# A change to a kernel

A Trainium2 kernel in raw Bass. Each change is traced through the code before it is run; then its result is given, and at the end why.

## The inputs

From the reference program:

~~~python
kernel_name = 'mk_conv_seq_d1_conv_nchw512_015edc'
_drawn_inputs = setup_inputs
def setup_inputs(seed: int = 0):
    np.random.seed(seed)
    _w = jnp.asarray
    def _rec_inputs():
        import jax
        import jax.numpy as jnp
        _gk = jax.random.key(seed)
        x = -9.26e-05 + 0.9999 * jax.random.normal(jax.random.fold_in(_gk, 1), (8, 512, 96, 96), jnp.float32)
        return x
    x = _rec_inputs()
    def _L0_conv_setup():
        import jax, jax.numpy as jnp
        import numpy as np
        N, C, H, W = (8, 512, 96, 96)
        CQK = C // 8
        NEG = -1e+30
        key = jax.random.key(seed)
        ks = jax.random.split(key, 8)
        s = 0.02
        return {'x': jax.random.normal(ks[0], (N, C, H, W), dtype=jnp.float32), 'wq': jax.random.normal(ks[1], (CQK, C), dtype=jnp.float32) * s, 'bq': jax.random.normal(ks[2], (CQK,), dtype=jnp.float32) * s, 'wk': jax.random.normal(ks[3], (CQK, C), dtype=jnp.float32) * s, 'bk': jax.random.normal(ks[4], (CQK,), dtype=jnp.float32) * s, 'wv': jax.random.normal(ks[5], (C, C), dtype=jnp.float32) * s, 'bv': jax.random.normal(ks[6], (C,), dtype=jnp.float32) * s, 'gamma': jnp.float32(0.5)}
    _L0_conv_all = _L0_conv_setup()
    _L0_conv_in = {k: v for k, v in _L0_conv_all.items() if k in ('wq', 'bq', 'wk', 'bk', 'wv', 'bv', 'gamma', )}
    del _L0_conv_all
    return {
        "x": x,
        "L0_conv_wq": _L0_conv_in["wq"],
        "L0_conv_bq": _L0_conv_in["bq"],
        "L0_conv_wk": _L0_conv_in["wk"],
        "L0_conv_bk": _L0_conv_in["bk"],
        "L0_conv_wv": _L0_conv_in["wv"],
        "L0_conv_bv": _L0_conv_in["bv"],
        "L0_conv_gamma": _L0_conv_in["gamma"],
    }
def setup_inputs(seed=0):
    import zlib
    import numpy as np
    out = dict(_drawn_inputs(seed))
    spreads = {}
    factors = {'L0_conv_bq': 8.0, 'L0_conv_bk': 8.0, 'L0_conv_bv': 5.513}
    for name, (base, spread) in spreads.items():
        noise = np.random.default_rng([zlib.crc32(name.encode()), seed]).standard_normal(out[name].shape)
        drawn = base * np.exp(spread * noise) if base else spread * noise
        out[name] = jnp.asarray(drawn.astype(out[name].dtype))
    for name, factor in factors.items():
        out[name] = (out[name] * factor).astype(out[name].dtype)
    return out
~~~

## The kernel

This version passes the check below. Parts that the changes do not touch are left out, as marked.

~~~python
from contextlib import ExitStack
import concourse.bass as bass
from concourse import mybir
F32 = mybir.dt.float32
F32R = mybir.dt.float32r
F16 = mybir.dt.float16
BF16 = mybir.dt.bfloat16
U32 = mybir.dt.uint32
ALU = mybir.AluOpType
ACT = mybir.ActivationFunctionType
AX = mybir.AxisListType
P = 128
N, C, H, W = 8, 512, 96, 96
CQ = C // 8
S = 96
CH = C // P
L = 4
BL = L * S
NB = S // L
PX = H * W
XR = 4
CP = XR * 4
NP = P // CP
PS = NB // NP
KEPT = 2
POOL_CH = 2
SPILT = CH - KEPT
NEG = -1e30
P_SCALE = 4096.0
X_SCALE = 4096.0
TINY = 2.0 ** -100
EXPONENT = 0x7F800000
def walk(eng, step, tail):
    for t in range(XR):
        step(t, t)
    with eng.Fori(1, NB // XR) as j:
        for u in range(XR):
            step(j * XR + u, XR + u)
    for t in range(NB, NB + tail):
        step(t, t)
def loop(eng, step, unroll):
    with eng.Fori(0, NB // unroll) as j:
        for u in range(unroll):
            step(j * unroll + u, u, j)
def inside(k):
    return 0 <= k < NB
def criss_cross(nc, x, wqkT, bqk, wvT, bv, gamma, out):
    ctx = ExitStack()
    with ctx:
        def sb(name, shape, dt):
            return ctx.enter_context(nc.sbuf_tensor(name, shape, dt))
        def sem(name):
            return ctx.enter_context(nc.semaphore(name))
        row_exp_dram = nc.dram_tensor("row_exp_dram", (S, NB, BL), F32, kind="Internal").ap()
        spill_dram = nc.dram_tensor("spill_dram", (SPILT, P, PX), F32, kind="Internal").ap()
        x_rows = x.rearrange("n (c p) (b l) w -> n b p c (l w)", p=P, l=L)
        out_rows = out.rearrange("n (c p) (b l) w -> n b p c (l w)", p=P, l=L)
        x_cols = x.rearrange("n (g c) y w -> n g y c w", c=CP)
        wv_hi = sb("wv_hi", [P, CH, C], F32R)
        wv_lo = sb("wv_lo", [P, CH, C], F32R)
        wqk_hi = sb("wqk_hi", [P, CH, P], F32R)
        wqk_lo = sb("wqk_lo", [P, CH, P], F32R)
        ident = sb("ident", [P, P], F32)
        ident_bf = sb("ident_bf", [S, S], BF16)
        neg_diag = sb("neg_diag", [S, L, S], BF16)
        bqk_sb = sb("bqk_sb", [P, 1], F32)
        gamma_sb = sb("gamma_sb", [P, 1], F32)
        bv_sb = sb("bv_sb", [P, CH], F32)
        gbv = sb("gbv", [P, CH], F32)
        x_ring = sb("x_ring", [P, XR, CH * BL], F32)
        x_amax = sb("x_amax", [P, NB], F32)
        scale_sb = sb("scale_sb", [P, 8], F32)
        amax1, amax_all, x_scale, x_unscale, power = (scale_sb[:, i:i + 1] for i in range(5))
        neg_max = sb("neg_max", [S, 2, L], F32)
        exp_sum = sb("exp_sum", [S, 2, L], F32)
        nmax = sb("nmax", [S, 2 * S], F32)
        esum = sb("esum", [S, 2 * S], F32)
        row_nmax, col_nmax = nmax[:, 0:S], nmax[:, S:2 * S]
        row_sum, col_sum = esum[:, 0:S], esum[:, S:2 * S]
        row_factor = sb("row_factor", [S, S], F32)
        col_factor = sb("col_factor", [S, S], F32)
        weight = sb("weight", [S, 2, BL], F32)
        kept = sb("kept", [P, KEPT, PX], F32)
        qk_all = kept[:, 0, :]
        col_exp = kept[0:S, 1, :]
        LOWER = 2 * PX * 2 // 4
        UPPER = 2 * S * P * 2 // 4
        area = sb("area", [P, LOWER + UPPER], F32)
        AREA = nc.lookup_mloc(area).addr
        def part(at, name, shape, dt, parts=P):
            return nc.alloc_sbuf_tensor_at(name, [parts, *shape], dt, offset=AREA + 4 * at)
        HALF = CH * BL
        xr_hi = [part(i * HALF, f"xr_hi{i}", [CH, BL], F32R) for i in range(2)]
        xr_lo = [part((2 + i) * HALF, f"xr_lo{i}", [CH, BL], F32R) for i in range(2)]
        at = 4 * HALF
        row_exp = [part(at + i * BL, f"row_exp{i}", [L, S], F32, S) for i in range(4)]
        av = part(at, "av", [CH, BL], F32)
        at += 4 * BL
        qk = [part(at + i * BL, f"qk{i}", [BL], F32) for i in range(2)]
        k_low = [part(at + (2 + i) * BL, f"k_low{i}", [BL], F32, CQ) for i in range(2)]
        spill_in = [part(at + i * SPILT * BL, f"spill_in{i}", [SPILT, BL], F32) for i in range(2)]
# ... lines 102 to 117 left out
        row_exp_in = [part(at + i * BL, f"row_exp_in{i}", [BL], F32, S) for i in range(2)]
        at += 2 * BL
        roww_hi = [part(at + i * BL // 2, f"roww_hi{i}", [BL], F16, S) for i in range(2)]
        at += BL
        roww_lo = [part(at + i * BL // 2, f"roww_lo{i}", [BL], F16, S) for i in range(2)]
        at += BL
        assert at <= LOWER + UPPER
        bank = [ctx.enter_context(nc.psum_tensor(f"bank{i}", [P, 512], F32)) for i in range(8)]
        qk_ps = [bank[0][:, 0:BL], bank[1][:, 0:BL]]
        e_ps = [bank[2][0:S, 0:BL], bank[3][0:S, 0:BL]]
        stat_ps = bank[4][0:S, 0:2 * S]
        factor_ps = bank[5][0:S, 0:S]
        colw_ps = [bank[6][0:S, 0:BL], bank[7][0:S, 0:BL]]
        col_ps = [bank[i][:, 0:BL] for i in range(4)]
        xt_ps = [bank[4][0:S, :], bank[5][0:S, :]]
        roww_ps = bank[6][0:S, 0:BL]
        row_ps = [bank[0][:, 0:BL], bank[1][:, 0:BL]]
        v_ps = [bank[2][:, 0:BL], bank[3][:, 0:BL]]
        SEED = 1
        s_const = sem("const_loaded")
        s_gamma = sem("gamma_loaded")
        s_id0 = sem("ident_cleared")
# ... lines 140 to 146 left out
        s_xlo2 = sem("xr_lo_second_ready")
        s_amax = sem("x_amax_ready")
        s_qk = sem("qk_projected")
        s_qkev = sem("qk_evacuated")
        s_big = sem("qk_kept")
        s_colqk = sem("qk_column_ready")
        s_klow = sem("k_low_ready")
        s_e = sem("energy_ready")
        s_nmax = sem("neg_max_ready")
        s_exp = sem("exp_ready")
        s_stat = sem("stats_kept")
        s_passed = sem("waits_passed")
        s_mkept = sem("neg_max_kept")
        s_rstore = [sem(f"row_exp_stored{i}") for i in range(XR)]
# ... lines 161 to 192 left out
        AMAX_AT, SCALE_AT, MAX_AT, COL_FACTOR_AT, CHAIN = 1, 6, 10, 16, 17
        XPI = 2 * NB + CH * NP
        LPS = XPI // XR
        def x_loaded(eng, n, first, b, k):
            eng.wait_ge(s_xin[k % XR], 16 * (n * LPS + first // XR + (b - k % XR) // XR + 1)
                        if isinstance(b, int) else (n * LPS + first // XR + 1) * 16 + (b - k % XR) * (16 // XR))
        def slot_stored(eng, sems, n, b, k):
            eng.wait_ge(sems[k % XR], 16 * SEED + n * (16 * NB // XR) + (b - k % XR) * (16 // XR))
        def all_stored(eng, sems, n):
            for s in sems:
                eng.wait_ge(s, 16 * SEED + n * (16 * NB // XR))
        def alone(eng):
            eng.sem_inc(s_passed, 1)
        block = ctx.enter_context(nc.Block())
        @block.sync
        def _(sp):
# ... lines 209 to 218 left out
            def load_rows(n, b, k):
                sp.dma_start(x_ring[:, k % XR, :].rearrange("p (c n) -> p c n", c=CH),
                             x_rows[n, b]).then_inc(s_xin[k % XR], 16)
            def load_cols(n, i, k):
                sp.dma_start(x_ring[0:S, k % XR, :].rearrange("p (c n) -> p c n", c=CP),
                             x_cols[n, i]).then_inc(s_xin[k % XR], 16)
            def image(n, more):
                def rows_step(t, k):
                    if k >= XR:
                        sp.wait_ge(s_xlo, n * NB + t - (XR - 1))
                        sp.wait_ge(s_xlo2, n * NB + t - (XR - 1))
                        sp.wait_ge(s_amax, n * NB + t - (XR - 1))
                        if inside(k):
                            load_rows(n, t, k)
                        else:
                            load_cols(n, t - NB, k)
                    if inside(k - 4):
                        sp.wait_ge(s_exp, n * (2 * NB) + t - 3)
                        sp.dma_start(row_exp_dram[:, t - 4, :],
                                     row_exp[k % 4][:, :, :].rearrange("p l n -> p (l n)")).then_inc(s_rstore[k % 4], 16)
                walk(sp, rows_step, 4)
                for g in range(CH):
# ... lines 241 to 281 left out
            with sp.Fori(0, N - 1) as n:
                image(n, True)
            image(N - 1, False)
            all_stored(sp, s_store, N)
        @block.gpsimd
        def _(pool):
            pool.memset(ident[:, :], 0.0).then_inc(s_id0, 1)
            pool.memset(ident_bf[:, :], 0.0).then_inc(s_id0, 1)
            pool.memset(neg_diag[:, :, :], 0.0).then_inc(s_id0, 1)
            pool.wait_ge(s_id0, 3)
            pool.affine_select(out=ident[:, :], in_=ident[:, :], compare_op=ALU.not_equal, fill=1.0, base=0,
                               pattern=[[-1, P]], channel_multiplier=1).then_inc(s_id, 1)
            pool.affine_select(out=ident_bf[:, :], in_=ident_bf[:, :], compare_op=ALU.not_equal, fill=1.0, base=0,
                               pattern=[[-1, S]], channel_multiplier=1).then_inc(s_id, 1)
            pool.affine_select(out=neg_diag[:, :, :], in_=neg_diag[:, :, :], compare_op=ALU.not_equal, fill=NEG,
                               base=0, pattern=[[0, L], [-1, S]], channel_multiplier=1).then_inc(s_id, 1)
            with pool.Fori(0, N) as n:
                def rows_step(t, k):
                    if inside(k):
                        x_loaded(pool, n, 0, t, k)
                        pool.wait_ge(s_xhi, n * NB + t + 1)
                        pool.tensor_tensor(xr_lo[k % 2][:, 0:POOL_CH, :].rearrange("p c n -> p (c n)"),
                                           x_ring[:, k % XR, 0:POOL_CH * BL],
                                           xr_hi[k % 2][:, 0:POOL_CH, :].rearrange("p c n -> p (c n)").bitcast(F32),
                                           ALU.subtract).then_inc(s_xlo, 1)
                    if inside(k - 1):
                        pool.wait_ge(s_qkev, n * NB + t)
                        alone(pool)
                        pool.tensor_copy(qk_all[:, bass.ds((t - 1) * BL, BL)], qk[(k - 1) % 2][:, :]).then_inc(s_big, 1)
                walk(pool, rows_step, 1)
                pool.wait_ge(s_dve, n * CHAIN + AMAX_AT)
                alone(pool)
                pool.partition_all_reduce(amax_all, amax1, P, bass.bass_isa.ReduceOp.max).then_inc(s_sall, 1)
                qk_by_col = qk_all.rearrange("p (y x) -> p x y", x=S)
                pool.wait_ge(s_big, (n + 1) * NB)
                alone(pool)
                def cols_step(t, k, j):
                    pool.wait_ge(s_e, n * (2 * NB) + NB + t - 1)
                    alone(pool)
                    pool.tensor_copy(qk[k % 2][:, :].rearrange("p (l y) -> p l y", l=L),
                                     qk_by_col[:, bass.ds(t * L, L), :]).then_inc(s_colqk, 1)
                loop(pool, cols_step, XR)
                pool.wait_ge(s_colf, n + 1)
                col_exp3 = col_exp.rearrange("p (x y) -> p x y", y=S)
                def colw_step(t, k):
                    if k >= 2:
                        pool.wait_ge(s_cwT, n * NB + t - 1)
                    pool.tensor_tensor(weight[:, k % 2, :].rearrange("p (l n) -> p l n", l=L),
                                       col_exp3[:, bass.ds(t * L, L), :],
                                       col_factor[:, bass.ds(t * L, L)].unsqueeze(2).to_broadcast([S, L, S]),
                                       ALU.mult).then_inc(s_cw, 1)
                walk(pool, colw_step, 0)
                pool.wait_ge(s_dve, (n + 1) * CHAIN)
                def out_step(t, k):
                    if inside(k):
# ... lines 337 to 341 left out
                        pool.tensor_tensor(weight[:, k % 2, :].rearrange("p (l n) -> p l n", l=L),
                                           row_exp_in[k % 2][:, :].rearrange("p (l n) -> p l n", l=L),
                                           row_factor[:, bass.ds(t * L, L)].unsqueeze(2).to_broadcast([S, L, S]),
                                           ALU.mult).then_inc(s_rw, 1)
                    if inside(k - 2):
                        for c in range(CH):
                            pool.wait_ge(s_avhi, n * (CH * NB) + (t - 2) * CH + c + 1)
                            pool.tensor_tensor(av_lo[k % 2][:, c, :], av[:, c, :],
                                               av_hi[k % 2][:, c, :].bitcast(F32), ALU.subtract).then_inc(s_avlo, 1)
                walk(pool, out_step, 2)
        @block.scalar
        def _(act):
            act.wait_ge(s_gamma, 16)
            act.wait_ge(s_const, 64)
            wv_in = x_ring[:, 0:2, :].rearrange("p s n -> p (s n)")[:, 0:CH * C].rearrange("p (c n) -> p c n", c=CH)
            wqk_in = x_ring[:, 2, 0:CH * P].rearrange("p (c n) -> p c n", c=CH)
            act.activation(wv_hi[:, :, :], wv_in, ACT.Copy, scale=gamma_sb[:, 0:1]).then_inc(s_whi, 1)
            act.activation(wqk_hi[:, :, :], wqk_in, ACT.Copy).then_inc(s_whi, 1)
            with act.Fori(0, N) as n:
                def exps(t, k, first, dest):
                    act.wait_ge(s_nmax, n * (2 * NB) + first + t + 1)
                    for r in range(L):
                        last = act.activation(dest[:, r, :], e_ps[k % 2][:, r * S:(r + 1) * S], ACT.Exp,
                                              bias=neg_max[:, k % 2, r:r + 1], accum_out=exp_sum[:, k % 2, r:r + 1])
                    last.then_inc(s_exp, 1)
                def rows_step(t, k):
                    if inside(k):
                        x_loaded(act, n, 0, t, k)
                        if k >= 2:
                            act.wait_ge(s_qk, n * NB + t - 1)
                        act.activation(xr_hi[k % 2][:, :, :].rearrange("p c n -> p (c n)"), x_ring[:, k % XR, :],
                                       ACT.Copy).then_inc(s_xhi, 1)
                    if inside(k - 1):
                        act.wait_ge(s_qk, n * NB + t)
                        if k - 1 >= 2:
                            act.wait_ge(s_big, n * NB + t - 2)
                            act.wait_ge(s_e, n * (2 * NB) + t - 2)
                        act.activation(qk[(k - 1) % 2][:, :], qk_ps[(k - 1) % 2], ACT.Identity,
                                       bias=bqk_sb[:, 0:1]).then_inc(s_qkev, 1)
                    if inside(k - 2):
                        if k - 2 >= 4:
                            slot_stored(act, s_rstore, n, t - 2, k - 2)
                        if k - 2 >= 2:
                            act.wait_ge(s_stat, n * (2 * NB) + t - 3)
                        exps(t - 2, k, 0, row_exp[(k - 2) % 4][:, :, :])
                walk(act, rows_step, 2)
                col_exp3 = col_exp.rearrange("p (x y) -> p x y", y=S)
                def split_piece(g, i, k):
                    x_loaded(act, n, NB + g * NP, i, k)
                    act.activation(xc_hi[:, :, bass.ds(i * CP, CP)].rearrange("p x c -> p c x"),
                                   x_ring[0:S, k % XR, :].rearrange("p (c n) -> p c n", c=CP), ACT.Copy,
                                   scale=x_scale[0:S, :]).then_inc(s_xchi, 1)
                act.wait_ge(s_dve, n * CHAIN + SCALE_AT)
                def cols_step(t, k, j):
                    if k % PS == 0:
                        split_piece(0, j * XR + k // PS, k // PS)
                    act.wait_ge(s_stat, n * (2 * NB) + NB + t - 1)
                    exps(t, k, NB, col_exp3[:, bass.ds(t * L, L), :])
                loop(act, cols_step, PS * XR)
                act.wait_ge(s_dve, n * CHAIN + MAX_AT)
                act.activation(row_nmax, row_nmax, ACT.Exp).then_inc(s_fexp, 1)
                act.activation(row_factor[:, :], row_factor[:, :], ACT.Exp).then_inc(s_fexp, 1)
                all_stored(act, s_rstore, n + 1)
                def colw_step(t, k):
                    act.wait_ge(s_cwT, n * NB + t + 1)
                    act.activation(colw_hi[:, bass.ds(t * L, L), :],
                                   colw_ps[k % 2].rearrange("p (l n) -> p l n", l=L), ACT.Copy).then_inc(s_cwhi, 1)
                walk(act, colw_step, 0)
                for g in range(CH):
                    if g >= KEPT:
                        act.wait_ge(s_spill[g - KEPT], n * 16 + 16)
                    kept_by_col = kept[:, g % KEPT, :].rearrange("p (y x) -> p x y", x=S)
                    with act.Fori(0, NB // 4) as j:
                        for u in (0, 2):
                            act.wait_ge(s_col, SEED + n * (CH * NB) + g * NB + j * 4 + u + 1)
                            act.activation(kept_by_col[:, bass.ds(j * (4 * L) + u * L, L), :],
                                           col_ps[u].rearrange("p (l n) -> p l n", l=L), ACT.Copy,
                                           scale=x_unscale).then_inc(s_evA, 1)
# ... lines 420 to 423 left out
                def out_step(t, k):
# ... lines 425 to 431 left out
                    for r in range(4):
# ... lines 433 to 436 left out
                        if inside(k - 1):
# ... lines 438 to 440 left out
                            act.activation(av_hi[(k - 1) % 2][:, r, :], av[:, r, :], ACT.Copy).then_inc(s_avhi, 1)
                walk(act, out_step, 1)
        @block.vector
        def _(dve):
            wv_in = x_ring[:, 0:2, :].rearrange("p s n -> p (s n)")[:, 0:CH * C].rearrange("p (c n) -> p c n", c=CH)
            wqk_in = x_ring[:, 2, 0:CH * P].rearrange("p (c n) -> p c n", c=CH)
            dve.wait_ge(s_const, 64)
            dve.wait_ge(s_gamma, 16)
# ... lines 449 to 453 left out
                                     op1=ALU.subtract).then_inc(s_wlo, 1)
            dve.tensor_tensor(wqk_lo[:, :, :], wqk_in, wqk_hi[:, :, :].bitcast(F32), ALU.subtract).then_inc(s_wlo, 1)
            with dve.Fori(0, N) as n:
                def lower_k(t, k, first):
                    if k >= 2 or first:
                        dve.wait_ge(s_e, n * (2 * NB) + first + t - 1)
                    dve.tensor_copy(k_low[k % 2][:, :], qk[k % 2][CQ:2 * CQ, :]).then_inc(s_klow, 1)
                def line_max(b, k):
                    dve.wait_ge(s_e, n * (2 * NB) + b + 1)
                    if k >= 2:
                        dve.wait_ge(s_exp, n * (2 * NB) + b - 1)
                    dve.tensor_reduce(neg_max[:, k % 2, :], e_ps[k % 2].rearrange("p (l n) -> p l n", l=L), AX.X,
                                      ALU.max, negate=True).then_inc(s_nmax, 1)
                    dve.wait_ge(s_nmax, n * (2 * NB) + b + 1)
                    dve.tensor_copy(nmax[:, bass.ds(b * L, L)], neg_max[:, k % 2, :]).then_inc(s_mkept, 1)
                def line_sum(b, k):
                    dve.wait_ge(s_exp, n * (2 * NB) + b + 1)
                    dve.tensor_copy(esum[:, bass.ds(b * L, L)], exp_sum[:, k % 2, :]).then_inc(s_stat, 1)
                def rows_step(t, k):
                    if inside(k):
                        x_loaded(dve, n, 0, t, k)
                        dve.tensor_reduce(x_amax[:, bass.ds(t, 1)], x_ring[:, k % XR, :], AX.X, ALU.max,
                                          apply_absolute_value=True).then_inc(s_amax, 1)
                        dve.wait_ge(s_xhi, n * NB + t + 1)
                        dve.tensor_tensor(xr_lo[k % 2][:, POOL_CH:CH, :].rearrange("p c n -> p (c n)"),
                                          x_ring[:, k % XR, POOL_CH * BL:CH * BL],
                                          xr_hi[k % 2][:, POOL_CH:CH, :].rearrange("p c n -> p (c n)").bitcast(F32),
                                          ALU.subtract).then_inc(s_xlo2, 1)
                    if inside(k - 1):
                        dve.wait_ge(s_qkev, n * NB + t)
                        lower_k(t - 1, k - 1, 0)
                    if inside(k - 2):
                        line_max(t - 2, k - 2)
                    if inside(k - 3):
                        line_sum(t - 3, k - 3)
                walk(dve, rows_step, 1)
                done = [0]
                def chain(ins):
                    done[0] += 1
                    ins.then_inc(s_dve, 1)
                    dve.wait_ge(s_dve, n * CHAIN + done[0])
                dve.wait_ge(s_amax, (n + 1) * NB)
                chain(dve.tensor_reduce(amax1, x_amax[:, :], AX.X, ALU.max))
                assert done[0] == AMAX_AT
                dve.wait_ge(s_sall, n + 1)
                chain(dve.tensor_scalar(amax_all, amax_all, TINY, None, ALU.max))
                chain(dve.tensor_scalar(power.bitcast(U32), amax_all.bitcast(U32), EXPONENT, None, ALU.bitwise_and))
                chain(dve.tensor_scalar(x_scale.bitcast(U32), amax_all.bitcast(U32), EXPONENT, EXPONENT,
# ... lines 502 to 505 left out
                def split_piece(g, i, k):
                    dve.wait_ge(s_xchi, n * (CH * NP) + g * NP + i + 1)
                    cols = xc_lo[:, :, bass.ds(i * CP, CP)], xc_hi[:, :, bass.ds(i * CP, CP)]
                    lo, hi = (v.rearrange("p x c -> p c x") for v in cols)
                    dve.scalar_tensor_tensor(out=lo, in0=x_ring[0:S, k % XR, :].rearrange("p (c n) -> p c n", c=CP),
                                             scalar=x_scale[0:S, :], in1=hi, op0=ALU.mult,
                                             op1=ALU.subtract).then_inc(s_xclo, 1)
                def cols_step(t, k, j):
                    dve.wait_ge(s_colqk, n * NB + t + 1)
                    lower_k(t, k, NB)
                    line_max(NB + t - 1, 4 + k - 1)
                    line_sum(NB + t - 2, 4 + k - 2)
                    if k % PS == 0:
                        split_piece(0, j * XR + k // PS, k // PS)
                alone(dve)
                loop(dve, cols_step, PS * XR)
                line_max(2 * NB - 1, 2 * NB - 1)
                line_sum(2 * NB - 2, 2 * NB - 2)
                line_sum(2 * NB - 1, 2 * NB - 1)
                dve.wait_ge(s_mkept, (n + 1) * (2 * NB))
                dve.wait_ge(s_stat, (n + 1) * (2 * NB))
                dve.wait_ge(s_statT, n + 1)
                joint = weight[:, 0, 0:S]
                col_sumT = weight[:, 0, S:2 * S]
                chain(dve.tensor_tensor(joint, stat_ps[:, 0:S], row_nmax, ALU.min))
                chain(dve.tensor_copy(col_sumT, stat_ps[:, S:2 * S]))
                chain(dve.tensor_tensor(row_nmax, joint, row_nmax, ALU.subtract))
                chain(dve.tensor_tensor(row_factor[:, :], joint, stat_ps[:, 0:S], ALU.subtract))
                assert done[0] == MAX_AT
                dve.wait_ge(s_fexp, 2 * n + 2)
# ... lines 536 to 544 left out
                dve.wait_ge(s_fT, n + 1)
                dve.tensor_copy(col_factor[:, :], factor_ps).then_inc(s_colf, 1)
                def colw_step(t, k):
                    dve.wait_ge(s_cwhi, n * NB + t + 1)
                    dve.tensor_tensor(colw_lo[:, bass.ds(t * L, L), :],
                                      colw_ps[k % 2].rearrange("p (l n) -> p l n", l=L),
                                      colw_hi[:, bass.ds(t * L, L), :], ALU.subtract).then_inc(s_cwlo, 1)
                walk(dve, colw_step, 0)
                for g in range(CH):
# ... lines 554 to 567 left out
                def out_step(t, k):
# ... lines 569 to 571 left out
                    for r in range(4):
# ... lines 573 to 577 left out
                        if inside(k - 1):
# ... lines 579 to 585 left out
                            else:
                                col = kept[:, r % KEPT, bass.ds((t - 1) * BL, BL)]
                            dve.scalar_tensor_tensor(out=av[:, r, :], in0=row_ps[r % 2], scalar=x_unscale, in1=col,
                                                     op0=ALU.mult, op1=ALU.add).then_inc(s_av, 1)
                        if inside(k - 2):
                            dve.wait_ge(s_v, SEED + n * (CH * NB) + (t - 2) * CH + r + 1)
                            res = x_ring[:, (k - 2) % XR, r * BL:(r + 1) * BL]
                            dve.scalar_tensor_tensor(out=res, in0=v_ps[r % 2], scalar=gbv[:, r:r + 1], in1=res,
                                                     op0=ALU.add, op1=ALU.add).then_inc(s_out, 1)
                walk(dve, out_step, 2)
        @block.tensor
        def _(pe):
            for s in (s_v, s_col, s_evA, s_evD):
                pe.sem_inc(s, SEED)
            pe.wait_ge(s_id, 3)
            pe.wait_ge(s_wlo, 2)
            with pe.Fori(0, N) as n:
                def energies(t, k, first, masked):
                    pe.wait_ge(s_klow, n * (2 * NB) + first + t + 1)
                    if k >= 2 or first:
                        pe.wait_ge(s_exp, n * (2 * NB) + first + t - 1)
                    if masked:
                        pe.matmul(e_ps[k % 2], ident_bf[:, :], neg_diag[:, :, :].rearrange("p l n -> p (l n)"),
                                  start=True, stop=False)
                    for r in range(L):
                        line = slice(r * S, (r + 1) * S)
                        last = pe.matmul(e_ps[k % 2][:, line], qk[k % 2][0:CQ, line], k_low[k % 2][:, line],
                                         start=not masked, stop=not masked or r == L - 1)
                    last.then_inc(s_e, 1)
                def rows_step(t, k):
                    if inside(k):
                        pe.wait_ge(s_xlo, n * NB + t + 1)
                        pe.wait_ge(s_xlo2, n * NB + t + 1)
                        if k >= 2:
                            pe.wait_ge(s_qkev, n * NB + t - 1)
                        for c in range(CH):
                            for i, (w, m) in enumerate(((wqk_hi, xr_hi), (wqk_lo, xr_hi), (wqk_hi, xr_lo))):
                                last = pe.matmul(qk_ps[k % 2], w[:, c, :], m[k % 2][:, c, :],
                                                 start=c == 0 and i == 0, stop=c == CH - 1 and i == 2)
                        last.then_inc(s_qk, 1)
                    if inside(k - 1):
                        energies(t - 1, k - 1, 0, False)
                walk(pe, rows_step, 1)
                def cols_step(t, k, j):
                    energies(t, k, NB, True)
                loop(pe, cols_step, XR)
                pe.wait_ge(s_stat, (n + 1) * (2 * NB))
                pe.wait_ge(s_mkept, (n + 1) * (2 * NB))
                pe.transpose(stat_ps[:, 0:S], col_nmax, ident[0:S, 0:S])
                pe.transpose(stat_ps[:, S:2 * S], col_sum, ident[0:S, 0:S]).then_inc(s_statT, 1)
                pe.wait_ge(s_dve, n * CHAIN + COL_FACTOR_AT)
                pe.transpose(factor_ps, weight[:, 0, S:2 * S], ident[0:S, 0:S]).then_inc(s_fT, 1)
                def colw_step(t, k):
                    pe.wait_ge(s_cw, n * NB + t + 1)
                    if k >= 2:
                        pe.wait_ge(s_cwlo, n * NB + t - 1)
                    for r in range(L):
                        line = slice(r * S, (r + 1) * S)
                        last = pe.transpose(colw_ps[k % 2][:, line], weight[:, k % 2, line], ident[0:S, 0:S])
                    last.then_inc(s_cwT, 1)
                walk(pe, colw_step, 0)
                pe.wait_ge(s_cwlo, (n + 1) * NB)
                alone(pe)
                with pe.Fori(0, CH) as g:
                    pe.wait_ge(s_xclo, n * (CH * NP) + g * NP + NP)
                    pe.wait_ge(s_evA, SEED + n * (CH * NB // 2) + g * (NB // 2))
                    pe.wait_ge(s_evD, SEED + n * (CH * NB // 2) + g * (NB // 2))
                    for b in range(NB):
# ... lines 654 to 656 left out
                        for r in range(L):
                            col = b * L + r
                            for i, (w, m) in enumerate(((xc_hi, colw_hi), (xc_hi, colw_lo), (xc_lo, colw_hi))):
                                last = pe.matmul(col_ps[b % 4][:, r * S:(r + 1) * S], w[:, col, :], m[:, col, :],
                                                 start=i == 0, stop=i == 2)
                        last.then_inc(s_col, 1)
                def out_step(t, k):
                    if inside(k):
# ... lines 665 to 667 left out
                        for r in range(L):
                            line = slice(r * S, (r + 1) * S)
                            last = pe.transpose(roww_ps[:, line], weight[:, k % 2, line], ident[0:S, 0:S])
                        last.then_inc(s_rwT, 1)
                        x_loaded(pe, n, NB + CH * NP, t, k)
                    for r in range(4):
                        if inside(k):
                            if k >= 1 or r >= 2:
                                pe.wait_ge(s_xtlo, n * (L * NB) + t * L + r - 1)
                            for c in range(CH):
                                last = pe.transpose(xt_ps[r % 2][:, c * P:(c + 1) * P],
                                                    x_ring[:, k % XR, c * BL + r * S:c * BL + (r + 1) * S],
                                                    ident[:, :])
                            last.then_inc(s_xT, 1)
                        if inside(k - 1):
                            s = (k - 1) % 2
# ... lines 684 to 688 left out
                            for row in range(L):
                                line = slice(row * S, (row + 1) * S)
                                for i, (w, m) in enumerate(((xt_hi, roww_hi), (xt_hi, roww_lo), (xt_lo, roww_hi))):
                                    last = pe.matmul(row_ps[r % 2][:, line], w[s][:, row, r * P:(r + 1) * P],
                                                     m[s][:, line], start=i == 0, stop=i == 2)
                            last.then_inc(s_row, 1)
                        if inside(k - 2):
                            s = (k - 2) % 2
                            if k - 2 >= 1 or r >= 2:
                                pe.wait_ge(s_out, n * (CH * NB) + (t - 2) * CH + r - 1)
                            for c in range(CH):
                                if r == 0:
                                    pe.wait_ge(s_avlo, n * (CH * NB) + (t - 2) * CH + c + 1)
                                for i, (w, m) in enumerate(((wv_hi, av_hi), (wv_lo, av_hi), (wv_hi, av_lo))):
                                    last = pe.matmul(v_ps[r % 2], w[:, c, r * P:(r + 1) * P], m[s][:, c, :],
                                                     start=c == 0 and i == 0, stop=c == CH - 1 and i == 2)
                            last.then_inc(s_v, 1)
                walk(pe, out_step, 2)
def kernel(**inputs):
# ... lines 708 to 721 left out
    for name, a in laid.items():
        arrays[f"in_{name}"] = a
        args.append(nc.dram_tensor(f"in_{name}", a.shape, _mybir.dt.from_np(a.dtype), kind="ExternalInput").ap())
    args.append(nc.dram_tensor("out_0", (N, C, H, W), _mybir.dt.float32, kind="ExternalOutput").ap())
# ... lines 726 to 729 left out
~~~

## The check

Each version is built for the chip and then run in the instruction-level simulator with its race detector on. The run must end, and the outputs must be finite and agree with the reference within bounds. A version can fail by a data race, a semaphore race, a deadlock, NaN or inf, wrong values, a read of memory that it has not written, or a refusal by the build. The simulator fills memory that was never written with NaN and refuses most reads of bytes that still belong to an earlier tile. The race detector takes semaphore waits and drains, with what follows from them, as order. Queue order serves between TensorE's matmuls and transposes, except in the row-tile case below; on another engine it does not order a compute instruction's write after an earlier compute instruction's read, whatever the distance. It also counts as data races, when nothing orders them, two engines on one PSUM bank and 32-partition quadrant, reads included; two matmuls from different row tiles of one tiling mode into one bank and quadrant; and two Pool instructions in which different Q7 cores both read or both write the same 16 partitions, the cores being counted from each operand's start partition. A wait on an engine's compute instruction covers its earlier compute instructions. Most reads of SBUF or PSUM bytes last written under another tensor's name are refused, padding included.

## Change 1, to the kernel above

~~~diff
--- before.py
+++ after.py
@@ -30,12 +30,12 @@
 X_SCALE = 4096.0
 TINY = 2.0 ** -100
 EXPONENT = 0x7F800000
-def walk(eng, step, tail):
-    for t in range(XR):
+def walk(eng, step, tail, peel=XR):
+    for t in range(peel):
         step(t, t)
-    with eng.Fori(1, NB // XR) as j:
+    with eng.Fori(peel // XR, NB // XR) as j:
         for u in range(XR):
-            step(j * XR + u, XR + u)
+            step(j * XR + u, peel + u)
     for t in range(NB, NB + tail):
         step(t, t)
 def loop(eng, step, unroll):
@@ -71,8 +71,8 @@
         x_amax = sb("x_amax", [P, NB], F32)
         scale_sb = sb("scale_sb", [P, 8], F32)
         amax1, amax_all, x_scale, x_unscale, power = (scale_sb[:, i:i + 1] for i in range(5))
-        neg_max = sb("neg_max", [S, 2, L], F32)
-        exp_sum = sb("exp_sum", [S, 2, L], F32)
+        neg_max = sb("neg_max", [S, 4, L], F32)
+        exp_sum = sb("exp_sum", [S, 4, L], F32)
         nmax = sb("nmax", [S, 2 * S], F32)
         esum = sb("esum", [S, 2 * S], F32)
         row_nmax, col_nmax = nmax[:, 0:S], nmax[:, S:2 * S]
@@ -124,10 +124,10 @@
         assert at <= LOWER + UPPER
         bank = [ctx.enter_context(nc.psum_tensor(f"bank{i}", [P, 512], F32)) for i in range(8)]
         qk_ps = [bank[0][:, 0:BL], bank[1][:, 0:BL]]
-        e_ps = [bank[2][0:S, 0:BL], bank[3][0:S, 0:BL]]
-        stat_ps = bank[4][0:S, 0:2 * S]
-        factor_ps = bank[5][0:S, 0:S]
-        colw_ps = [bank[6][0:S, 0:BL], bank[7][0:S, 0:BL]]
+        e_ps = [bank[2 + i][0:S, 0:BL] for i in range(4)]
+        stat_ps = bank[6][0:S, 0:2 * S]
+        factor_ps = bank[7][0:S, 0:S]
+        colw_ps = [bank[4][0:S, 0:BL], bank[5][0:S, 0:BL]]
         col_ps = [bank[i][:, 0:BL] for i in range(4)]
         xt_ps = [bank[4][0:S, :], bank[5][0:S, :]]
         roww_ps = bank[6][0:S, 0:BL]
@@ -304,11 +304,11 @@
                                            x_ring[:, k % XR, 0:POOL_CH * BL],
                                            xr_hi[k % 2][:, 0:POOL_CH, :].rearrange("p c n -> p (c n)").bitcast(F32),
                                            ALU.subtract).then_inc(s_xlo, 1)
-                    if inside(k - 1):
-                        pool.wait_ge(s_qkev, n * NB + t)
+                    if inside(k - 2):
+                        pool.wait_ge(s_qkev, n * NB + t - 1)
                         alone(pool)
-                        pool.tensor_copy(qk_all[:, bass.ds((t - 1) * BL, BL)], qk[(k - 1) % 2][:, :]).then_inc(s_big, 1)
-                walk(pool, rows_step, 1)
+                        pool.tensor_copy(qk_all[:, bass.ds((t - 2) * BL, BL)], qk[k % 2][:, :]).then_inc(s_big, 1)
+                walk(pool, rows_step, 2)
                 pool.wait_ge(s_dve, n * CHAIN + AMAX_AT)
                 alone(pool)
                 pool.partition_all_reduce(amax_all, amax1, P, bass.bass_isa.ReduceOp.max).then_inc(s_sall, 1)
@@ -361,8 +361,8 @@
                 def exps(t, k, first, dest):
                     act.wait_ge(s_nmax, n * (2 * NB) + first + t + 1)
                     for r in range(L):
-                        last = act.activation(dest[:, r, :], e_ps[k % 2][:, r * S:(r + 1) * S], ACT.Exp,
-                                              bias=neg_max[:, k % 2, r:r + 1], accum_out=exp_sum[:, k % 2, r:r + 1])
+                        last = act.activation(dest[:, r, :], e_ps[k % 4][:, r * S:(r + 1) * S], ACT.Exp,
+                                              bias=neg_max[:, k % 4, r:r + 1], accum_out=exp_sum[:, k % 4, r:r + 1])
                     last.then_inc(s_exp, 1)
                 def rows_step(t, k):
                     if inside(k):
@@ -371,20 +371,19 @@
                             act.wait_ge(s_qk, n * NB + t - 1)
                         act.activation(xr_hi[k % 2][:, :, :].rearrange("p c n -> p (c n)"), x_ring[:, k % XR, :],
                                        ACT.Copy).then_inc(s_xhi, 1)
-                    if inside(k - 1):
-                        act.wait_ge(s_qk, n * NB + t)
-                        if k - 1 >= 2:
-                            act.wait_ge(s_big, n * NB + t - 2)
-                            act.wait_ge(s_e, n * (2 * NB) + t - 2)
-                        act.activation(qk[(k - 1) % 2][:, :], qk_ps[(k - 1) % 2], ACT.Identity,
+                    if inside(k - 2):
+                        act.wait_ge(s_qk, n * NB + t - 1)
+                        if k - 2 >= 2:
+                            act.wait_ge(s_big, n * NB + t - 3)
+                            act.wait_ge(s_e, n * (2 * NB) + t - 3)
+                        act.activation(qk[k % 2][:, :], qk_ps[k % 2], ACT.Identity,
                                        bias=bqk_sb[:, 0:1]).then_inc(s_qkev, 1)
-                    if inside(k - 2):
-                        if k - 2 >= 4:
-                            slot_stored(act, s_rstore, n, t - 2, k - 2)
-                        if k - 2 >= 2:
-                            act.wait_ge(s_stat, n * (2 * NB) + t - 3)
-                        exps(t - 2, k, 0, row_exp[(k - 2) % 4][:, :, :])
-                walk(act, rows_step, 2)
+                    if inside(k - 4):
+                        if k - 4 >= 4:
+                            slot_stored(act, s_rstore, n, t - 4, k - 4)
+                            act.wait_ge(s_stat, n * (2 * NB) + t - 7)
+                        exps(t - 4, k - 4, 0, row_exp[k % 4][:, :, :])
+                walk(act, rows_step, 4, 2 * XR)
                 col_exp3 = col_exp.rearrange("p (x y) -> p x y", y=S)
                 def split_piece(g, i, k):
                     x_loaded(act, n, NB + g * NP, i, k)
@@ -395,7 +394,7 @@
                 def cols_step(t, k, j):
                     if k % PS == 0:
                         split_piece(0, j * XR + k // PS, k // PS)
-                    act.wait_ge(s_stat, n * (2 * NB) + NB + t - 1)
+                    act.wait_ge(s_stat, n * (2 * NB) + NB + t - 3)
                     exps(t, k, NB, col_exp3[:, bass.ds(t * L, L), :])
                 loop(act, cols_step, PS * XR)
                 act.wait_ge(s_dve, n * CHAIN + MAX_AT)
@@ -460,33 +459,33 @@
                     dve.tensor_copy(k_low[k % 2][:, :], qk[k % 2][CQ:2 * CQ, :]).then_inc(s_klow, 1)
                 def line_max(b, k):
                     dve.wait_ge(s_e, n * (2 * NB) + b + 1)
-                    if k >= 2:
-                        dve.wait_ge(s_exp, n * (2 * NB) + b - 1)
-                    dve.tensor_reduce(neg_max[:, k % 2, :], e_ps[k % 2].rearrange("p (l n) -> p l n", l=L), AX.X,
+                    if k >= 4:
+                        dve.wait_ge(s_exp, n * (2 * NB) + b - 3)
+                    dve.tensor_reduce(neg_max[:, k % 4, :], e_ps[k % 4].rearrange("p (l n) -> p l n", l=L), AX.X,
                                       ALU.max, negate=True).then_inc(s_nmax, 1)
                     dve.wait_ge(s_nmax, n * (2 * NB) + b + 1)
-                    dve.tensor_copy(nmax[:, bass.ds(b * L, L)], neg_max[:, k % 2, :]).then_inc(s_mkept, 1)
+                    dve.tensor_copy(nmax[:, bass.ds(b * L, L)], neg_max[:, k % 4, :]).then_inc(s_mkept, 1)
                 def line_sum(b, k):
                     dve.wait_ge(s_exp, n * (2 * NB) + b + 1)
-                    dve.tensor_copy(esum[:, bass.ds(b * L, L)], exp_sum[:, k % 2, :]).then_inc(s_stat, 1)
+                    dve.tensor_copy(esum[:, bass.ds(b * L, L)], exp_sum[:, k % 4, :]).then_inc(s_stat, 1)
                 def rows_step(t, k):
                     if inside(k):
                         x_loaded(dve, n, 0, t, k)
-                        dve.tensor_reduce(x_amax[:, bass.ds(t, 1)], x_ring[:, k % XR, :], AX.X, ALU.max,
-                                          apply_absolute_value=True).then_inc(s_amax, 1)
                         dve.wait_ge(s_xhi, n * NB + t + 1)
                         dve.tensor_tensor(xr_lo[k % 2][:, POOL_CH:CH, :].rearrange("p c n -> p (c n)"),
                                           x_ring[:, k % XR, POOL_CH * BL:CH * BL],
                                           xr_hi[k % 2][:, POOL_CH:CH, :].rearrange("p c n -> p (c n)").bitcast(F32),
                                           ALU.subtract).then_inc(s_xlo2, 1)
-                    if inside(k - 1):
-                        dve.wait_ge(s_qkev, n * NB + t)
-                        lower_k(t - 1, k - 1, 0)
+                        dve.tensor_reduce(x_amax[:, bass.ds(t, 1)], x_ring[:, k % XR, :], AX.X, ALU.max,
+                                          apply_absolute_value=True).then_inc(s_amax, 1)
                     if inside(k - 2):
-                        line_max(t - 2, k - 2)
+                        dve.wait_ge(s_qkev, n * NB + t - 1)
+                        lower_k(t - 2, k - 2, 0)
                     if inside(k - 3):
-                        line_sum(t - 3, k - 3)
-                walk(dve, rows_step, 1)
+                        line_max(t - 3, k - 3)
+                    if inside(k - 5):
+                        line_sum(t - 5, k - 5)
+                walk(dve, rows_step, 2, 2 * XR)
                 done = [0]
                 def chain(ins):
                     done[0] += 1
@@ -514,14 +513,14 @@
                     dve.wait_ge(s_colqk, n * NB + t + 1)
                     lower_k(t, k, NB)
                     line_max(NB + t - 1, 4 + k - 1)
-                    line_sum(NB + t - 2, 4 + k - 2)
+                    line_sum(NB + t - 3, 4 + k - 3)
                     if k % PS == 0:
                         split_piece(0, j * XR + k // PS, k // PS)
                 alone(dve)
                 loop(dve, cols_step, PS * XR)
                 line_max(2 * NB - 1, 2 * NB - 1)
-                line_sum(2 * NB - 2, 2 * NB - 2)
-                line_sum(2 * NB - 1, 2 * NB - 1)
+                for b in range(2 * NB - 3, 2 * NB):
+                    line_sum(b, b)
                 dve.wait_ge(s_mkept, (n + 1) * (2 * NB))
                 dve.wait_ge(s_stat, (n + 1) * (2 * NB))
                 dve.wait_ge(s_statT, n + 1)
@@ -602,14 +601,14 @@
             with pe.Fori(0, N) as n:
                 def energies(t, k, first, masked):
                     pe.wait_ge(s_klow, n * (2 * NB) + first + t + 1)
-                    if k >= 2 or first:
-                        pe.wait_ge(s_exp, n * (2 * NB) + first + t - 1)
+                    if k >= 4 or first:
+                        pe.wait_ge(s_exp, n * (2 * NB) + first + t - 3)
                     if masked:
-                        pe.matmul(e_ps[k % 2], ident_bf[:, :], neg_diag[:, :, :].rearrange("p l n -> p (l n)"),
+                        pe.matmul(e_ps[k % 4], ident_bf[:, :], neg_diag[:, :, :].rearrange("p l n -> p (l n)"),
                                   start=True, stop=False)
                     for r in range(L):
                         line = slice(r * S, (r + 1) * S)
-                        last = pe.matmul(e_ps[k % 2][:, line], qk[k % 2][0:CQ, line], k_low[k % 2][:, line],
+                        last = pe.matmul(e_ps[k % 4][:, line], qk[k % 2][0:CQ, line], k_low[k % 2][:, line],
                                          start=not masked, stop=not masked or r == L - 1)
                     last.then_inc(s_e, 1)
                 def rows_step(t, k):
@@ -623,9 +622,9 @@
                                 last = pe.matmul(qk_ps[k % 2], w[:, c, :], m[k % 2][:, c, :],
                                                  start=c == 0 and i == 0, stop=c == CH - 1 and i == 2)
                         last.then_inc(s_qk, 1)
-                    if inside(k - 1):
-                        energies(t - 1, k - 1, 0, False)
-                walk(pe, rows_step, 1)
+                    if inside(k - 2):
+                        energies(t - 2, k - 2, 0, False)
+                walk(pe, rows_step, 2)
                 def cols_step(t, k, j):
                     energies(t, k, NB, True)
                 loop(pe, cols_step, XR)
~~~

### Trace

**Step 1. Hunks, in order.**
- `walk` gains `peel=XR`; `Fori(peel // XR, NB // XR)`, with k = `peel + u`.
- `neg_max` and `exp_sum` grow from 2 to 4 slots.
- `e_ps` moves from banks 2–3 to 2–5; `stat_ps` to 6, `factor_ps` to 7, `colw_ps` to 4–5.
- Pool: the copy into `qk_all` lags 2, tail 2.
- ACT: `exps` uses k % 4; evacuation lags 2; exps lag 4; peel 8, tail 4; the column `s_stat` wait loosens to t - 3.
- DVE: `line_max`/`line_sum` use % 4; amax moves after `xr_lo`; lags are 2, 3, 5; peel 8, tail 2; the column sum lags 3; three sums follow the loop.
- PE: `energies` waits only if k >= 4 or first, on `t - 3`; uses `e_ps[k % 4]`; lags 2, tail 2.

**Step 2. The walk.** NB = 24. With peel 8, t = 0..7 is peeled, then j = 2..5 gives t = 8..23 with k = 8..11, then the tail. t and k agree mod 4. With peel 4, k = 4..7 as before. `x_loaded` with integer b = 4, k = 4, gives 16·(n·LPS + 0 + 1 + 1), the second load of slot 0. That is right.

**Step 3. Coverage of lines.**
- ACT evacuates t-2 = 0..23, and exps t-4 = 0..23 (tail to 27).
- DVE: `lower_k` 0..23 (t to 25), `line_max` 0..22, `line_sum` 0..20.
- Columns t = 0: `line_max(23, 3)` and `line_sum(21, 1)`, slots 3 and 1, matching 23 % 4 and 21 % 4.
- At t = 23: max 46, sum 44. Then max 47 and `range(2 * NB - 3, 2 * NB)` = 45, 46, 47.

All 48 occur once and in order, so the counts fit `(n + 1) * (2 * NB)`.

**Step 4. Does PE skip a needed wait in the row loop?** PE keeps peel 4, so `energies(t - 2, k - 2)` sees k-2 = 2, 3, 4, 5 on every trip. For 2 and 3, `if k >= 4 or first` is false. At t = 8, line 6 writes `e_ps[2]` (bank 4), last read by exps of line 2; `s_exp` >= 3 is needed. Line 5 waited only for 2. The remaining wait is `s_klow` >= 7, from `lower_k(6)` at DVE step 8. DVE step 7 ran `line_sum(t - 5, ...)` = line 2, with `wait_ge(s_exp, ... + 3)`. Line 7 likewise follows `line_sum(3)` at step 8. For line 18, `lower_k` is at step 20 and `line_sum(14)` at step 19 waits for 15 = 18 - 3. The order follows through DVE. DVE's own read in `line_max(2)` is covered by the same increment.

**Step 5. Does DVE skip one too?** In rows its peel is 8, so steady `line_max` has k-3 >= 5, and the wait is always issued. In columns, k = 0 gives 4+k-1 = 3, which skips it, also at t = 12: line 35 writes `neg_max` slot 3, last read by exps 31 (`s_exp` >= 32). At t = 11, `line_sum(32)` waited for 33. At t = 0, line 23 needs 20, and `line_sum(20)` waited for 21. The DVE copy's earlier read of a slot must also precede the new write: `line_max(b)` waits `s_e` b+1, whose matmul waited on `lower_k(b)`, issued after the copy of line b-4. Covered.

**Step 6. ACT's slots.** Exps of m = t-4 write `exp_sum[m % 4]`, last read by `line_sum(m - 4)`, count m-3; the wait is `t - 7` = m-3. In columns, line 24+t needs 21+t, and the wait says so. `row_exp[k % 4]` at b = 4 waits 16 + n·96 + 16, which is one store of slot 0; b = 20 adds 80, five stores. SP still stores `t - 4` from `row_exp[k % 4]` after `s_exp` t-3. Lines 0–3 of a new image follow `all_stored` and the `s_nmax` of a DVE past all its earlier sums.

**Step 7. qk and qk_ps.** Evacuating m = t-2 waits `s_qk` m+1, `s_big` m-1 and `s_e` m-1: row m-2 was copied and multiplied, and `s_e` implies `lower_k` too. PE writes `qk_ps` row t after `s_qkev` t-1, which is row t-2. `xr_hi`, `xr_lo` still follow `s_qk` t-1. The column `cols_step` in Pool waits `s_e` 23 at t = 0, which is row 22, the last user of slot 0.

**Step 8. Deadlock in rows?** ACT step t needs PE rows t-2, energies t-4 (PE step t-2), Pool copy t-4 (Pool step t-2) and `line_max(t - 4)` (DVE step t-1). DVE step t needs evacuation t-2 (ACT step t, placed before its exps), energies t-3 (PE step t-1) and exps t-5 (ACT step t-1). PE row t needs evacuation t-2, at ACT step t; `energies(t-2)` needs DVE step t. SP loads row t before it waits for exps t-4. The moved amax still increments before the SP load t+4 that waits for it. No cycle.

**Step 9. Deadlock at the phase change?** ACT's exps 23 needs `line_max(23)`, which is DVE column step 0. DVE reaches it after the chain, which needs `s_amax` and Pool's `s_sall`, then `s_colqk`; Pool needs `s_big` 24 and `s_e` 23. None needs exps 23. Then `line_sum(21)` needs exps 21 (`s_nmax` 22, already given), and `split_piece` waits `s_xchi`, which ACT gives after exps 23. At t = 3 ACT's second piece follows exps of line 26: `line_max(26)` precedes DVE's split in step 3, and `s_stat` >= 23 came at step 1. It runs.

**Step 10. Moved banks.** Column line 24 writes bank 2 after `s_exp` 21. `stat_ps` (6) and `factor_ps` (7) share no bank with `e_ps`. `colw_ps` in 4–5 is first written after PE's `s_stat` (n+1)·48, so every exps and maximum is over. `xt_ps` in 4–5 follows PE's `s_cwlo` (n+1)·NB; DVE's read there came after `s_cwhi`. `roww_ps` (6) follows DVE's chain reads, through `COL_FACTOR_AT`. In the next image, lines 2 and 3 write banks 4–5 after `s_klow` 3 and 4, which cover DVE's earlier reads of `xt_ps`. ACT's reads of `xt_ps` are partly left out in `out_step`; the row matmuls consume `xt_hi` before PE can get there.

**Step 11. Space.** Bytes per partition: weights 20480, ident and masks 1472, small vectors 40, `x_ring` 24576, `x_amax` 96, `scale_sb` 32, `neg_max`+`exp_sum` 128, `nmax`+`esum` 1536, factors 768, `weight` 3072, `kept` 73728, `area` 86016: 211944. The Trainium skill's SBUF page leaves about 208 KiB, so about 900 remain; rounding four tiny vectors to 32 bytes costs 88. The growth is 64. Lines 102–117 are left out but sit among `part` views. PSUM stays at 8 banks. Operand kinds are unchanged.

**Step 12. Weighing.** No fault was found. The riskiest new access is PE's unwaited write of `e_ps[2]` and `e_ps[3]` in the steady row loop. It is closed by `line_sum(t - 5, k - 5)` running before the next step's `lower_k`, whose `s_klow` PE awaits. The arithmetic is unchanged, so the values should hold. The forecast is a pass.

Verdict before the run: it passes the check (chance of passing: 90 in 100).

### Result

The version passed the check.

## Why change 1 passed

A near version deadlocked:

~~~text
DeadlockException: Deadlock detected!
simulate(): machine quiescent with 5 timeline(s) still parked — deadlock:
  Core 0: ACT waits for DVE, DVE waits for ACT.
  The program has branches, so an instruction said to be still to come may never run.
  Core 0: ACT is stuck at I-1971 (EventSemaphore, just before kernel.py:364): stats_kept (Sem123) is 16 and must be >= 17. DVE I-3360 (TensorCopy, kernel.py:470) adds 1 on each pass of its loop, and DVE is stuck in that loop at I-3471; 19 more instructions would add to it.
[cut]
~~~

From that version to this one:

~~~diff
--- before.py
+++ after.py
@@ -31,10 +31,10 @@
 TINY = 2.0 ** -100
 EXPONENT = 0x7F800000
-def walk(eng, step, tail):
-    for t in range(XR):
+def walk(eng, step, tail, peel=XR):
+    for t in range(peel):
         step(t, t)
-    with eng.Fori(1, NB // XR) as j:
+    with eng.Fori(peel // XR, NB // XR) as j:
         for u in range(XR):
-            step(j * XR + u, XR + u)
+            step(j * XR + u, peel + u)
     for t in range(NB, NB + tail):
         step(t, t)
@@ -384,5 +384,5 @@
                             act.wait_ge(s_stat, n * (2 * NB) + t - 7)
                         exps(t - 4, k - 4, 0, row_exp[k % 4][:, :, :])
-                walk(act, rows_step, 4)
+                walk(act, rows_step, 4, 2 * XR)
                 col_exp3 = col_exp.rearrange("p (x y) -> p x y", y=S)
                 def split_piece(g, i, k):
@@ -486,5 +486,5 @@
                     if inside(k - 5):
                         line_sum(t - 5, k - 5)
-                walk(dve, rows_step, 2)
+                walk(dve, rows_step, 2, 2 * XR)
                 done = [0]
                 def chain(ins):
~~~

The easiest place to break is DVE's `if inside(k - 5):` before `line_sum(t - 5, k - 5)`. `inside` is evaluated on k as the code is built, so steady k must stand for a full pipeline. `walk(dve, rows_step, 2, 2 * XR)` gives k = 8..11, hence k - 5 = 3..6, and every trip emits all four sums: lines 0..20 by the end of the walk.

The near version peeled four steps, so steady k was 4..7. At k = 4, k - 5 = -1 and the sum vanished on every trip: lines 3, 7, 11 and 15 (t = 8, 12, 16, 20) were lost. The peeled steps gave none, the loop 15, and tail t = 24 one: 16, the message's value.

ACT in its tail at t = 24 runs `act.wait_ge(s_stat, n * (2 * NB) + t - 7)`, which is 17 in image 0. DVE's next sum, `line_sum(20)`, waits for `s_exp` >= 21, which ACT gives only after that wait. That is an ACT–DVE cycle, as the message prints; the part that names the DVE wait is cut.

The ACT hunk restores waits too: with k = 4..7, `if k - 4 >= 4` omits the `slot_stored` and `s_stat` waits from the loop. What that omission alone does is not run. The deciding rule comes from the code.

On a chip. No chip run of this version is shown, and a pass in the simulator leaves that open.

The trace in hindsight. The forecast was right. Step 3 decided it: its count of `line_sum` 0..20, and all 48 lines once and in order, is exactly what the near version lacked. It rests on step 2's k = 8..11, though no step says that the larger peel is what keeps `inside(k - 5)` true.

Step 8 is incomplete: its list for ACT omits the `s_stat` wait, the one in the message. For `t - 7`, the last sum needed is line t - 8, made at DVE step t - 3, so the cycle check still holds.

Step 10 rests partly on left-out lines for ACT's reads of `xt_ps`, and step 11 on left-out lines 102 to 117. The pass settles both for the checker.

To carry over. When a stage's lag is deepened in a software-pipelined loop whose guards are evaluated on a build-time k, check for each engine that the smallest steady k passes every `inside(k - lag)` and every `k - lag >= depth` guard, or that another wait covers the gap. Then count the semaphore's increments up to the first tail wait.
